# DLRM forward pass: embedding gathers, pairwise interactions and MLP layers

A Trainium2 kernel in raw Bass, and a series of changes to it. Each change is traced through the code, then its result is given.

The kernel takes 512 samples in four tiles of 128. Pool turns row numbers into 104 indirect gathers, one per tile and field, into `gathered`; it spaces them with memsets of `pace`, and in tiles 1 to 3 it holds after fields 7 and 10 until `inter_done` shows that the first or second half of the previous tile's interaction matmuls is done. TensorE transposes field pairs into the `turned` banks, ScalarE and VectorE copy them into `emb`, and one small matmul per sample writes its pairwise products into a partition quadrant of `inter`, from which `move` spreads them into `pairs`. Field and pair products accumulate in `acc`, and three more layers follow, once for the first 384 samples and once for the last tile. Every crossing between engines is ordered by an explicit semaphore count.

## The inputs

The reference program's inputs, by name, type and shape:

~~~text
r_dense: float32 [512, 13]
r_sparse_idx: int32 [512, 26]
L0_rec_emb_tables: float32 [26, 12500, 64]
L0_rec_dw1: float32 [13, 64]
L0_rec_db1: float32 [64]
L0_rec_dw2: float32 [64, 64]
L0_rec_db2: float32 [64]
L0_rec_ow1: float32 [2079, 512]
L0_rec_ob1: float32 [512]
L0_rec_ow2: float32 [512, 256]
L0_rec_ob2: float32 [256]
L0_rec_ow3: float32 [256, 128]
L0_rec_ob3: float32 [128]
L0_rec_ow4: float32 [128, 1]
L0_rec_ob4: float32 [1]
~~~

## The kernel

This version passes the check below.

~~~python
from contextlib import ExitStack
import concourse.bass as bass
from concourse import mybir
B = 512
NF = 26
V = 12500
D = 64
ND = 13
NE = NF + 1
H1, H2, H3 = 512, 256, 128
P = 128
TILES = B // P
LAST = TILES - 1
FIELD_CHUNKS = NF // 2
QUAD = 32
GROUPS = [(0, 4), (4, 8), (8, 12), (12, 13)]
NG = len(GROUPS)
SLOTS = 7
QUAD_SLOTS = [6, 6, 7, 7]
PLACES = 4 * SLOTS
DENSE_PLACE = SLOTS - 1
IDLE_PLACE = 2 * SLOTS - 1
EVEN_PLACE = 2 * SLOTS
ODD_PLACES = [0, 1, 2, 3, 7, 8, 9, 10, 4, 5, 11, 12, 27]
ONES_ROW = PLACES
CHUNKS = FIELD_CHUNKS + SLOTS
W_GROUP = 4
W_GROUPS = CHUNKS // W_GROUP
BANK_FROM = [0, P // 2, P]
EARLY = LAST * P
PACE = 256
HOLDS = [7, 10]
Z1_STEPS = [(0, 1), (1, 2), (2, 4)]
K1 = H1 // P
LAYER2_STEPS = [[(0, 0)], [(0, 1), (1, 0), (1, 1)], [(0, 2), (0, 3), (1, 2), (1, 3)]]
DENSE_X, DENSE_W1, DENSE_W2, DENSE_B1, DENSE_B2 = 0, B, B + D, B + 2 * D, B + 2 * D + 1
DENSE_COLS = B + 2 * D + 2
IDENT, OW2, OW3 = 0, P, P + 4 * H2
OW4 = OW3 + 2 * H3
OB2, OB3, OB4 = OW4 + 1, OW4 + 3, OW4 + 4
SMALL_COLS = OW4 + 5
F32 = mybir.dt.float32
I32 = mybir.dt.int32
ACT = mybir.ActivationFunctionType
ALU = mybir.AluOpType
def place(field):
    return EVEN_PLACE + field // 2 if field % 2 == 0 else ODD_PLACES[field // 2]
def build(nc, idx, tables, dense_pack, small_pack, w1, out):
    with ExitStack() as ctx:
        def sb(name, shape, dt=F32):
            return ctx.enter_context(nc.sbuf_tensor(name, shape, dt))
        def ps(name, shape):
            return ctx.enter_context(nc.psum_tensor(name, shape, F32))
        def sem(name):
            return ctx.enter_context(nc.semaphore(name))
        idx_raw = sb("idx_raw", [P, TILES, NF], I32)
        idx_wrap = sb("idx_wrap", [P, TILES, NF], I32)
        idx_pos = sb("idx_pos", [P, TILES, NF], I32)
        table_base = sb("table_base", [P, TILES, NF], I32)
        rows = sb("rows", [P, TILES, NF], I32)
        gathered = sb("gathered", [P, TILES, NF, D])
        pace = sb("pace", [P, TILES * NF, PACE], mybir.dt.uint8)
        dense_sb = sb("dense_sb", [D, DENSE_COLS])
        small = sb("small", [P, SMALL_COLS])
        dense_h = sb("dense_h", [D, B])
        dense_emb = sb("dense_emb", [D, B])
        w = sb("w", [P, CHUNKS, H1])
        emb = sb("emb", [P, B, PLACES])
        pairs = sb("pairs", [P, TILES, SLOTS, P])
        z1 = sb("z1", [P, TILES, H1])
        z1t = sb("z1t", [P, K1, B])
        z2t = sb("z2t", [P, H2 // P, B])
        z3t = sb("z3t", [P, B])
        y = sb("y", [1, B])
        ident = small[:, IDENT:IDENT + P]
        ow2 = small[:, OW2:OW2 + 4 * H2].rearrange("p (k n) -> p k n", k=4)
        ow3 = small[:, OW3:OW3 + 2 * H3].rearrange("p (k n) -> p k n", k=2)
        ow4 = small[:, OW4:OW4 + 1]
        turned = [ps(f"turned{i}", [P, 512]) for i in range(2)]
        inter = [ps(f"inter{i}", [P, 512]) for i in range(2)]
        acc = [ps(f"acc{t}", [P, H1]) for t in range(TILES)]
        dense_mm1, dense_mm2 = inter[0][0:D, :], inter[1][0:D, :]
        idx_in = sem("idx_in")
        later_idx_in = sem("later_idx_in")
        base_made = sem("base_made")
        idx_step = sem("idx_step")
        rows_ready = sem("rows_ready")
        rows_done = sem("rows_done")
        dense_in = sem("dense_in")
        small_in = sem("small_in")
        w_in = [sem(f"w_in{i}") for i in range(W_GROUPS)]
        dense_mm = sem("dense_mm")
        dense_act = sem("dense_act")
        ones_set = sem("ones_set")
        group_in = [[sem(f"group_in{t}_{g}") for g in range(NG)] for t in range(TILES)]
        gathers_held = sem("gathers_held")
        group_turned = sem("group_turned")
        kept_act = sem("kept_act")
        kept_dve = sem("kept_dve")
        dense_placed = sem("dense_placed")
        inter_done = sem("inter_done")
        moved_act = sem("moved_act")
        moved_dve = sem("moved_dve")
        acc_done = sem("acc_done")
        z1_done = sem("z1_done")
        z1_turn = sem("z1_turn")
        z1t_done = sem("z1t_done")
        z2_mm = sem("z2_mm")
        z2_act = sem("z2_act")
        z2_dve = sem("z2_dve")
        z3_mm = sem("z3_mm")
        z3_act = sem("z3_act")
        y_mm = sem("y_mm")
        y_done = sem("y_done")
        y_out = sem("y_out")
        block = ctx.enter_context(nc.Block())
        def tile_of(t):
            return slice(t * P, (t + 1) * P)
        def evens(t, g):
            c0, c1 = GROUPS[g]
            return emb[:, tile_of(t), EVEN_PLACE + c0:EVEN_PLACE + c1].rearrange("p b c -> p c b")
        def odds(t, g):
            c0, c1 = GROUPS[g]
            if g == 2:
                return emb[0:D, tile_of(t), 0:2 * SLOTS].rearrange("p b (h s) -> p h s b", s=SLOTS)[:, :, 4:6, :]
            first = ODD_PLACES[c0]
            return emb[0:D, tile_of(t), first:first + c1 - c0].rearrange("p b c -> p c b")
        def turned_odds(g):
            c0, c1 = GROUPS[g]
            bank = turned[g % 2][D:P, 0:(c1 - c0) * P]
            if g == 2:
                return bank.rearrange("p (h s b) -> p h s b", h=2, s=2)
            return bank.rearrange("p (c b) -> p c b", b=P)
        def turned_all(g):
            c0, c1 = GROUPS[g]
            return turned[g % 2][:, 0:(c1 - c0) * P].rearrange("p (c b) -> p c b", b=P)
        def move(copy, t, k, quads):
            b0, b1 = BANK_FROM[k:k + 2]
            bank = inter[k]
            for j in quads:
                for q in range(4):
                    top = QUAD_SLOTS[q]
                    src = bank[QUAD * j:QUAD * j + PLACES, 0:(b1 - b0) // 4 * PLACES] \
                        .rearrange("p (n g) -> p n g", g=PLACES)[:, :, SLOTS * q:SLOTS * q + top]
                    dst = pairs[QUAD * q:QUAD * q + PLACES, t, 0:top, b0:b1] \
                        .rearrange("p s (n j) -> p n s j", j=4)[:, :, :, j]
                    last = copy(dst, src)
            return last
        def z1_bank(t, step):
            return (inter[0], inter[1], turned[0])[step] if t == LAST else acc[t]
        @block.sync
        def _(sp):
            sp.dma_start(idx_raw[:, 0:1, :], idx[:, 0:1, :]).then_inc(idx_in, 16)
            sp.dma_start(idx_raw[:, 1:TILES, :], idx[:, 1:TILES, :]).then_inc(later_idx_in, 16)
            for g in range(W_GROUPS):
                groups = slice(g * W_GROUP, (g + 1) * W_GROUP)
                sp.dma_start(w[:, groups, :], w1[:, groups, :]).then_inc(w_in[g], 16)
            sp.wait_ge(y_done, 2)
            sp.dma_start(out, y[:]).then_inc(y_out, 16)
            sp.wait_ge(y_out, 16)
        @block.gpsimd
        def _(pool):
            nc.gpsimd.iota(table_base[:], pattern=[[0, TILES], [V, NF]], base=0,
                           channel_multiplier=0).then_inc(base_made, 1)
            pool.wait_ge(rows_ready, 1)
            for t in range(TILES):
                if t == 1:
                    pool.wait_ge(rows_done, 1)
                for g, (c0, c1) in enumerate(GROUPS):
                    for s in range(2 * c0, 2 * c1):
                        pool.indirect_dma_start(
                            out=gathered[:, t, s, :], out_offset=None, in_=tables,
                            in_offset=bass.IndirectOffsetOnAxis(ap=rows[:, t, s:s + 1], axis=0),
                        ).then_inc(group_in[t][g], 16)
                        paced = nc.gpsimd.memset(pace[:, t * NF + s, :], 0)
                        if t and s in HOLDS:
                            paced.then_inc(gathers_held, 1)
                            pool.wait_ge(inter_done, 2 * (t - 1) + HOLDS.index(s) + 1)
        @block.tensor
        def _(pe):
            pe.wait_ge(dense_in, 16)
            nc.tensor.matmul(dense_mm1, dense_sb[0:ND, DENSE_W1:DENSE_W1 + D],
                             dense_sb[0:ND, DENSE_X:DENSE_X + B], start=True, stop=True).then_inc(dense_mm, 1)
            pe.wait_ge(dense_act, 1)
            nc.tensor.matmul(dense_mm2, dense_sb[:, DENSE_W2:DENSE_W2 + D],
                             dense_h[:], start=True, stop=True).then_inc(dense_mm, 1)
            pe.wait_ge(small_in, 16)
            def turn(t, g):
                c0, c1 = GROUPS[g]
                pe.wait_ge(group_in[t][g], 2 * (c1 - c0) * 16)
                if g >= 2:
                    kept(t, g - 2)
                elif t:
                    kept(t - 1, g + 2)
                for c in range(c0, c1):
                    mm = nc.tensor.transpose(turned[g % 2][:, (c - c0) * P:(c - c0 + 1) * P],
                                             gathered[:, t, 2 * c:2 * c + 2, :].rearrange("p f d -> p (f d)"), ident)
                if t == LAST and g == NG - 1:
                    moved(t - 1)
                    mm = nc.tensor.transpose(inter[0][:, 0:P],
                                             gathered[:, t, 2 * c0:2 * c0 + 2, :].rearrange("p f d -> p (f d)"), ident)
                mm.then_inc(group_turned, 1)
            def kept(t, g):
                pe.wait_ge(kept_dve if g % 2 else kept_act, t * 2 + g // 2 + 1)
                if t == LAST and g == NG - 1:
                    pe.wait_ge(kept_act, t * 2 + 3)
            def field_products(t, g, chunks=None):
                if t == 0:
                    pe.wait_ge(w_in[g], 16)
                kept(t, g)
                for c in range(*(chunks or GROUPS[g])):
                    nc.tensor.matmul(acc[t][:], emb[:, tile_of(t), place(2 * c)], w[:, c, :],
                                     start=(c == 0), stop=False)
            def interactions(t, k):
                if k == 0:
                    if t == 0:
                        pe.wait_ge(dense_placed, 1)
                    kept(t, 2)
                    kept(t, 3)
                    if t:
                        moved(t - 1)
                if t < LAST:
                    pe.wait_ge(gathers_held, 2 * t + k + 1)
                for b in range(BANK_FROM[k], BANK_FROM[k + 1]):
                    j, n = b % 4, (b - BANK_FROM[k]) // 4
                    mm = nc.tensor.matmul(inter[k][QUAD * j:QUAD * j + PLACES, n * PLACES:(n + 1) * PLACES],
                                          emb[0:D, t * P + b, :], emb[0:D, t * P + b, :], start=True, stop=True)
                mm.then_inc(inter_done, 1)
            def moved(t):
                pe.wait_ge(moved_act, t + 1)
                pe.wait_ge(moved_dve, t + 1)
            def pair_product(t):
                if t == 0:
                    pe.wait_ge(w_in[W_GROUPS - 2], 16)
                    pe.wait_ge(w_in[W_GROUPS - 1], 16)
                moved(t)
                for s in range(SLOTS):
                    mm = nc.tensor.matmul(acc[t][:], pairs[:, t, s, :], w[:, FIELD_CHUNKS + s, :],
                                          start=False, stop=(s == SLOTS - 1))
                mm.then_inc(acc_done, 1)
            def z1_to_features(t, steps):
                for step, (k0, k1) in enumerate(steps):
                    pe.wait_ge(z1_done, t + step + 1)
                    bank = z1_bank(t, step)
                    for k in range(k0, k1):
                        mm = nc.tensor.transpose(bank[:, k * P:(k + 1) * P],
                                                 z1[:, t, k * P:(k + 1) * P], ident)
                    mm.then_inc(z1_turn, 1)
            def layer2(samples, done, steps, banks):
                n = samples.stop - samples.start
                for step, products in enumerate(steps):
                    pe.wait_ge(z1t_done, done + step + 1)
                    for m, k in products:
                        mm = nc.tensor.matmul(banks[m][:, 0:n], ow2[:, k, m * P:(m + 1) * P],
                                              z1t[:, k, samples], start=(k == 0), stop=(k == K1 - 1))
                        if k == K1 - 1:
                            mm.then_inc(z2_mm, 1)
            def layer3(samples, part, bank):
                n = samples.stop - samples.start
                pe.wait_ge(z2_act, part + 1)
                nc.tensor.matmul(bank[:, 0:n], ow3[:, 0, :], z2t[:, 0, samples], start=True, stop=False)
                pe.wait_ge(z2_dve, part + 1)
                nc.tensor.matmul(bank[:, 0:n], ow3[:, 1, :], z2t[:, 1, samples], start=False, stop=True) \
                  .then_inc(z3_mm, 1)
            def layer4(samples, part, bank):
                n = samples.stop - samples.start
                pe.wait_ge(z3_act, part + 1)
                nc.tensor.matmul(bank[0:1, 0:n], ow4, z3t[:, samples], start=True, stop=True).then_inc(y_mm, 1)
            early, late = slice(0, EARLY), slice(EARLY, B)
            at_once = [(0, K1)]
            for t in range(TILES):
                if t:
                    interactions(t - 1, 0)
                turn(t, 0)
                if t:
                    interactions(t - 1, 1)
                field_products(t, 0)
                if t:
                    pair_product(t - 1)
                    z1_to_features(t - 1, at_once)
                turn(t, 1)
                if t < LAST:
                    field_products(t, 1)
                    turn(t, 2)
                    field_products(t, 2)
                    turn(t, 3)
                    field_products(t, 3)
            layer2(early, LAST - 1, [[(m, k) for m in range(2) for k in range(K1)]], (acc[0], acc[1]))
            field_products(LAST, 1)
            layer3(early, 0, acc[2])
            layer4(early, 0, acc[0])
            turn(LAST, 2)
            turn(LAST, 3)
            c0, c1 = GROUPS[2]
            interactions(LAST, 0)
            field_products(LAST, 2, (c0, c0 + 2))
            interactions(LAST, 1)
            field_products(LAST, 2, (c0 + 2, c1))
            field_products(LAST, 3)
            pair_product(LAST)
            z1_to_features(LAST, Z1_STEPS)
            layer2(late, LAST, LAYER2_STEPS, (acc[1], acc[2]))
            layer3(late, 1, turned[1])
            layer4(late, 1, inter[0])
        @block.scalar
        def _(act):
            act.dma_start(dense_sb[:], dense_pack).then_inc(dense_in, 16)
            act.dma_start(small[:], small_pack).then_inc(small_in, 16)
            act.wait_ge(dense_in, 16)
            act.wait_ge(dense_mm, 1)
            nc.scalar.activation(dense_h[:], dense_mm1, ACT.Relu,
                                 bias=dense_sb[:, DENSE_B1:DENSE_B1 + 1]).then_inc(dense_act, 1)
            act.wait_ge(dense_mm, 2)
            nc.scalar.activation(dense_emb[:], dense_mm2, ACT.Relu,
                                 bias=dense_sb[:, DENSE_B2:DENSE_B2 + 1]).then_inc(dense_act, 1)
            act.wait_ge(small_in, 16)
            def keep(t, g):
                act.wait_ge(group_turned, t * NG + g + 1)
                nc.scalar.activation(evens(t, g), turned_all(g), ACT.Copy)
                nc.scalar.activation(odds(t, g), turned_odds(g), ACT.Copy).then_inc(kept_act, 1)
            def moves(t, k):
                act.wait_ge(inter_done, t * 2 + k + 1)
                last = move(lambda dst, src: nc.scalar.activation(dst, src, ACT.Copy), t, k, (0, 1))
                if k == 1:
                    last.then_inc(moved_act, 1)
            def z1_relu(t, steps):
                act.wait_ge(acc_done, t + 1)
                for k0, k1 in steps:
                    nc.scalar.activation(z1[:, t, k0 * P:k1 * P], acc[t][:, k0 * P:k1 * P], ACT.Relu).then_inc(z1_done, 1)
            def z2_relu(samples, part, bank):
                act.wait_ge(z2_mm, part * 2 + 1)
                nc.scalar.activation(z2t[:, 0, samples], bank[:, 0:samples.stop - samples.start], ACT.Relu,
                                     bias=small[:, OB2:OB2 + 1]).then_inc(z2_act, 1)
            def z3_relu(samples, part, bank):
                act.wait_ge(z3_mm, part + 1)
                nc.scalar.activation(z3t[:, samples], bank[:, 0:samples.stop - samples.start], ACT.Relu,
                                     bias=small[:, OB3:OB3 + 1]).then_inc(z3_act, 1)
            act.wait_ge(ones_set, 2)
            act.wait_ge(dense_act, 2)
            nc.scalar.activation(emb[0:D, :, DENSE_PLACE], dense_emb[:], ACT.Copy)
            nc.scalar.activation(pairs[0:D, :, SLOTS - 1, :], dense_emb[:].rearrange("p (t b) -> p t b", b=P),
                                 ACT.Copy).then_inc(dense_placed, 1)
            early, late = slice(0, EARLY), slice(EARLY, B)
            at_once = [(0, K1)]
            for t in range(TILES):
                if t:
                    moves(t - 1, 0)
                keep(t, 0)
                if t:
                    moves(t - 1, 1)
                    z1_relu(t - 1, at_once)
                if t == LAST:
                    z2_relu(early, 0, acc[0])
                    z3_relu(early, 0, acc[2])
                keep(t, 2)
            act.wait_ge(group_turned, TILES * NG)
            nc.scalar.activation(odds(LAST, NG - 1), inter[0][D:P, 0:P].rearrange("p (c b) -> p c b", b=P), ACT.Copy) \
              .then_inc(kept_act, 1)
            moves(LAST, 0)
            moves(LAST, 1)
            z1_relu(LAST, Z1_STEPS)
            z2_relu(late, 1, acc[1])
            z3_relu(late, 1, turned[1])
        @block.vector
        def _(dve):
            dve.wait_ge(idx_in, 16)
            def row_numbers(n, tiles, done):
                nc.vector.tensor_scalar(idx_wrap[:, tiles, :], idx_raw[:, tiles, :], 0, V, ALU.is_lt, ALU.mult) \
                  .then_inc(idx_step, 1)
                dve.wait_ge(idx_step, n + 1)
                nc.vector.scalar_tensor_tensor(idx_pos[:, tiles, :], idx_raw[:, tiles, :], -V,
                                               idx_wrap[:, tiles, :], ALU.max, ALU.add).then_inc(idx_step, 1)
                dve.wait_ge(idx_step, n + 2)
                dve.wait_ge(base_made, 1)
                nc.vector.scalar_tensor_tensor(rows[:, tiles, :], idx_pos[:, tiles, :], V - 1,
                                               table_base[:, tiles, :], ALU.min, ALU.add).then_inc(done, 1)
            row_numbers(0, slice(0, 1), rows_ready)
            dve.wait_ge(later_idx_in, 16)
            row_numbers(2, slice(1, TILES), rows_done)
            nc.vector.memset(pairs[:], 1.0).then_inc(ones_set, 1)
            nc.vector.memset(emb[:, :, IDLE_PLACE], 0.0).then_inc(ones_set, 1)
            dve.wait_ge(small_in, 16)
            def keep(t, g):
                dve.wait_ge(group_turned, t * NG + g + 1)
                nc.vector.tensor_copy(evens(t, g), turned_all(g))
                nc.vector.tensor_copy(odds(t, g), turned_odds(g)).then_inc(kept_dve, 1)
            def moves(t, k):
                dve.wait_ge(inter_done, t * 2 + k + 1)
                last = move(nc.vector.tensor_copy, t, k, (2, 3))
                if k == 1:
                    last.then_inc(moved_dve, 1)
            def z1_features(t, steps):
                for step, (k0, k1) in enumerate(steps):
                    dve.wait_ge(z1_turn, t + step + 1)
                    nc.vector.tensor_copy(z1t[:, k0:k1, tile_of(t)],
                                          z1_bank(t, step)[:, k0 * P:k1 * P].rearrange("p (k b) -> p k b", b=P)) \
                      .then_inc(z1t_done, 1)
            def z2_relu(samples, part, bank):
                dve.wait_ge(z2_mm, part * 2 + 2)
                nc.vector.tensor_scalar(z2t[:, 1, samples], bank[:, 0:samples.stop - samples.start],
                                        small[:, OB2 + 1:OB2 + 2], 0.0, ALU.add, ALU.max).then_inc(z2_dve, 1)
            def outputs(samples, part, bank):
                dve.wait_ge(y_mm, part + 1)
                nc.vector.tensor_scalar(y[:, samples], bank[0:1, 0:samples.stop - samples.start],
                                        small[0:1, OB4:OB4 + 1], None, ALU.add).then_inc(y_done, 1)
            early, late = slice(0, EARLY), slice(EARLY, B)
            at_once = [(0, K1)]
            for t in range(TILES):
                if t:
                    moves(t - 1, 0)
                    moves(t - 1, 1)
                    z1_features(t - 1, at_once)
                keep(t, 1)
                if t == LAST:
                    z2_relu(early, 0, acc[1])
                    outputs(early, 0, acc[0])
                if t < LAST:
                    keep(t, 3)
            dve.wait_ge(group_turned, TILES * NG)
            nc.vector.tensor_copy(evens(LAST, NG - 1), turned_all(NG - 1)).then_inc(kept_dve, 1)
            moves(LAST, 0)
            moves(LAST, 1)
            z1_features(LAST, Z1_STEPS)
            z2_relu(late, 1, acc[2])
            outputs(late, 1, inter[0])
def lay_out(inputs):
    import numpy as np
    def given(name):
        return np.asarray(inputs[name])
    ow1 = given("L0_rec_ow1")
    w1 = np.zeros((P, CHUNKS, H1), ow1.dtype)
    fields = ow1[D:NE * D].reshape(FIELD_CHUNKS, P, H1)
    w1[:, 0:FIELD_CHUNKS] = fields.transpose(1, 0, 2)
    places = [DENSE_PLACE, *(place(s) for s in range(NF))]
    for g in range(1, NE):
        q, slot = divmod(places[g], SLOTS)
        for f in range(g):
            pair = NE * D + f * NE - f * (f + 1) // 2 + g - f - 1
            w1[QUAD * q + places[f], FIELD_CHUNKS + slot] = ow1[pair]
    w1[0:D, CHUNKS - 1] = ow1[0:D]
    w1[ONES_ROW, FIELD_CHUNKS] = given("L0_rec_ob1")
    dense_pack = np.zeros((D, DENSE_COLS), ow1.dtype)
    dense_pack[0:ND, DENSE_X:DENSE_X + B] = given("r_dense").T
    dense_pack[0:ND, DENSE_W1:DENSE_W1 + D] = given("L0_rec_dw1")
    dense_pack[:, DENSE_W2:DENSE_W2 + D] = given("L0_rec_dw2")
    dense_pack[:, DENSE_B1] = given("L0_rec_db1")
    dense_pack[:, DENSE_B2] = given("L0_rec_db2")
    small = np.zeros((P, SMALL_COLS), ow1.dtype)
    small[:, IDENT:IDENT + P] = np.eye(P, dtype=ow1.dtype)
    small[:, OW2:OW2 + 4 * H2] = given("L0_rec_ow2").reshape(4, P, H2).transpose(1, 0, 2).reshape(P, -1)
    small[:, OW3:OW3 + 2 * H3] = given("L0_rec_ow3").reshape(2, P, H3).transpose(1, 0, 2).reshape(P, -1)
    small[:, OW4:OW4 + 1] = given("L0_rec_ow4")
    small[:, OB2:OB2 + 2] = given("L0_rec_ob2").reshape(2, P).T
    small[:, OB3] = given("L0_rec_ob3")
    small[0, OB4] = given("L0_rec_ob4")[0]
    idx = given("r_sparse_idx").reshape(TILES, P, NF).transpose(1, 0, 2)
    return {
        "idx": np.ascontiguousarray(idx),
        "tables": given("L0_rec_emb_tables").reshape(NF * V, D),
        "dense_pack": dense_pack,
        "small_pack": small,
        "w1": w1,
    }
def kernel(**inputs):
    import concourse.bacc as bacc
    from concourse.bass_utils import run_bass_kernel_spmd
    nc = bacc.Bacc("TRN2", target_bir_lowering=False, num_devices=1)
    arrays = lay_out(inputs)
    args = [nc.dram_tensor(name, a.shape, mybir.dt.from_np(a.dtype), kind="ExternalInput").ap()
            for name, a in arrays.items()]
    out = nc.dram_tensor("out", (1, B), F32, kind="ExternalOutput").ap()
    build(nc, *args, out)
    got = run_bass_kernel_spmd(nc, [arrays], core_ids=[0])
    return got.results[0]["out"].reshape(B, 1)
~~~

## The check

Each version is built for the chip and then run in the instruction-level simulator with its race detector on. The run must end, and the outputs must be finite and agree with the reference within bounds. A version can fail by a data race (a PSUM bank conflict among them), a semaphore race, a deadlock, NaN or inf, wrong values, a read of memory that it has not written, or a refusal by the build. The simulator fills memory that was never written with NaN and refuses most reads of bytes that still belong to an earlier tile.

## Change 1, to the kernel above

~~~diff
--- before.py
+++ after.py
@@ -26,9 +26,10 @@
 CHUNKS = FIELD_CHUNKS + SLOTS
 W_GROUP = 4
 W_GROUPS = CHUNKS // W_GROUP
-BANK_FROM = [0, P // 2, P]
+GROUP = P // 4
+HALF = GROUP // 2
 EARLY = LAST * P
-PACE = 256
+WINDOW = 3
 HOLDS = [7, 10]
 Z1_STEPS = [(0, 1), (1, 2), (2, 4)]
 K1 = H1 // P
@@ -59,7 +60,6 @@
         table_base = sb("table_base", [P, TILES, NF], I32)
         rows = sb("rows", [P, TILES, NF], I32)
         gathered = sb("gathered", [P, TILES, NF, D])
-        pace = sb("pace", [P, TILES * NF, PACE], mybir.dt.uint8)
         dense_sb = sb("dense_sb", [D, DENSE_COLS])
         small = sb("small", [P, SMALL_COLS])
         dense_h = sb("dense_h", [D, B])
@@ -135,16 +135,13 @@
             c0, c1 = GROUPS[g]
             return turned[g % 2][:, 0:(c1 - c0) * P].rearrange("p (c b) -> p c b", b=P)
         def move(copy, t, k, quads):
-            b0, b1 = BANK_FROM[k:k + 2]
-            bank = inter[k]
             for j in quads:
+                first = j * GROUP + k * HALF
                 for q in range(4):
                     top = QUAD_SLOTS[q]
-                    src = bank[QUAD * j:QUAD * j + PLACES, 0:(b1 - b0) // 4 * PLACES] \
-                        .rearrange("p (n g) -> p n g", g=PLACES)[:, :, SLOTS * q:SLOTS * q + top]
-                    dst = pairs[QUAD * q:QUAD * q + PLACES, t, 0:top, b0:b1] \
-                        .rearrange("p s (n j) -> p n s j", j=4)[:, :, :, j]
-                    last = copy(dst, src)
+                    src = inter[k][QUAD * j:QUAD * j + PLACES, 0:HALF * PLACES] \
+                        .rearrange("p (n g) -> p g n", g=PLACES)[:, SLOTS * q:SLOTS * q + top, :]
+                    last = copy(pairs[QUAD * q:QUAD * q + PLACES, t, 0:top, first:first + HALF], src)
             return last
         def z1_bank(t, step):
             return (inter[0], inter[1], turned[0])[step] if t == LAST else acc[t]
@@ -163,18 +160,24 @@
             nc.gpsimd.iota(table_base[:], pattern=[[0, TILES], [V, NF]], base=0,
                            channel_multiplier=0).then_inc(base_made, 1)
             pool.wait_ge(rows_ready, 1)
+            def landed(n):
+                if n >= 0:
+                    t, s = divmod(n, NF)
+                    g = s // (2 * W_GROUP)
+                    pool.wait_ge(group_in[t][g], (s - 2 * GROUPS[g][0] + 1) * 16)
             for t in range(TILES):
                 if t == 1:
                     pool.wait_ge(rows_done, 1)
                 for g, (c0, c1) in enumerate(GROUPS):
                     for s in range(2 * c0, 2 * c1):
+                        held = t > 0 and s in HOLDS
+                        landed(t * NF + s - WINDOW)
                         pool.indirect_dma_start(
                             out=gathered[:, t, s, :], out_offset=None, in_=tables,
                             in_offset=bass.IndirectOffsetOnAxis(ap=rows[:, t, s:s + 1], axis=0),
+                            engine_sem=gathers_held if held else None,
                         ).then_inc(group_in[t][g], 16)
-                        paced = nc.gpsimd.memset(pace[:, t * NF + s, :], 0)
-                        if t and s in HOLDS:
-                            paced.then_inc(gathers_held, 1)
+                        if held:
                             pool.wait_ge(inter_done, 2 * (t - 1) + HOLDS.index(s) + 1)
         @block.tensor
         def _(pe):
@@ -221,10 +224,11 @@
                         moved(t - 1)
                 if t < LAST:
                     pe.wait_ge(gathers_held, 2 * t + k + 1)
-                for b in range(BANK_FROM[k], BANK_FROM[k + 1]):
-                    j, n = b % 4, (b - BANK_FROM[k]) // 4
-                    mm = nc.tensor.matmul(inter[k][QUAD * j:QUAD * j + PLACES, n * PLACES:(n + 1) * PLACES],
-                                          emb[0:D, t * P + b, :], emb[0:D, t * P + b, :], start=True, stop=True)
+                for n in range(HALF):
+                    for j in range(4):
+                        b = t * P + j * GROUP + k * HALF + n
+                        mm = nc.tensor.matmul(inter[k][QUAD * j:QUAD * j + PLACES, n * PLACES:(n + 1) * PLACES],
+                                              emb[0:D, b, :], emb[0:D, b, :], start=True, stop=True)
                 mm.then_inc(inter_done, 1)
             def moved(t):
                 pe.wait_ge(moved_act, t + 1)
@@ -286,10 +290,13 @@
                     turn(t, 3)
                     field_products(t, 3)
             layer2(early, LAST - 1, [[(m, k) for m in range(2) for k in range(K1)]], (acc[0], acc[1]))
-            field_products(LAST, 1)
+            c0, c1 = GROUPS[1]
+            field_products(LAST, 1, (c0, c0 + 1))
             layer3(early, 0, acc[2])
+            field_products(LAST, 1, (c0 + 1, c0 + 3))
+            turn(LAST, 2)
             layer4(early, 0, acc[0])
-            turn(LAST, 2)
+            field_products(LAST, 1, (c0 + 3, c1))
             turn(LAST, 3)
             c0, c1 = GROUPS[2]
             interactions(LAST, 0)
~~~

The change drops the `pace` memsets, makes Pool wait through `landed` for the gather three places back, signals `gathers_held` through `engine_sem`, gives each quadrant contiguous samples, and interleaves the tail's tensor work. Two things are to be checked: whether each `landed` count on `group_in` can be reached only once the gather it names has landed, and whether `move` writes each product to its sample's column of `pairs`.

With `WINDOW = 3`, `landed(t * NF + s - WINDOW)` is called with -3, -2 and -1 in front of gathers 0, 1 and 2, and `if n >= 0:` skips the wait. All three are therefore issued back to back, each with `.then_inc(group_in[t][g], 16)` on `group_in[0][0]`. In front of gather 3 Pool waits for that semaphore at 16, which is meant to name gather 0, while 48 increments are outstanding. The Trainium skill, "DMA: Bandwidth & Descriptors", states that a DMA's engines finish independently and that two DMAs in flight on one semaphore fill each other's count. Gathers 1 and 2 can supply the 16, so the wait has several possible causes.

`interactions` puts sample `j * GROUP + k * HALF + n` at partition `QUAD * j`, column `n * PLACES`; `move` reads it there and writes column `first + n`. That place holds.

On a chip no gathered value would be wrong: each gather owns its slice of `gathered`, and `turn` awaits the group's full count. The check still counts this as a semaphore race.

Verdict: it fails with a semaphore race.

Result: the version failed with a semaphore race.

~~~text
SemaphoreRace: Pool (I-77) waits for semaphore $116 group_in0_0 >= 16, which can be met by Pool (I-68) (incremented it to 16) and also by Pool (I-74) (incremented it to 48): on hardware the wait may pass after either.
~~~

## Change 2, to the kernel above

~~~diff
--- before.py
+++ after.py
@@ -26,10 +26,12 @@
 CHUNKS = FIELD_CHUNKS + SLOTS
 W_GROUP = 4
 W_GROUPS = CHUNKS // W_GROUP
-BANK_FROM = [0, P // 2, P]
+GROUP = P // 4
+HALF = GROUP // 2
 EARLY = LAST * P
-PACE = 256
+PACE = 192
 HOLDS = [7, 10]
+UNPACED_FROM = 18
 Z1_STEPS = [(0, 1), (1, 2), (2, 4)]
 K1 = H1 // P
 LAYER2_STEPS = [[(0, 0)], [(0, 1), (1, 0), (1, 1)], [(0, 2), (0, 3), (1, 2), (1, 3)]]
@@ -135,16 +137,13 @@
             c0, c1 = GROUPS[g]
             return turned[g % 2][:, 0:(c1 - c0) * P].rearrange("p (c b) -> p c b", b=P)
         def move(copy, t, k, quads):
-            b0, b1 = BANK_FROM[k:k + 2]
-            bank = inter[k]
             for j in quads:
+                first = j * GROUP + k * HALF
                 for q in range(4):
                     top = QUAD_SLOTS[q]
-                    src = bank[QUAD * j:QUAD * j + PLACES, 0:(b1 - b0) // 4 * PLACES] \
-                        .rearrange("p (n g) -> p n g", g=PLACES)[:, :, SLOTS * q:SLOTS * q + top]
-                    dst = pairs[QUAD * q:QUAD * q + PLACES, t, 0:top, b0:b1] \
-                        .rearrange("p s (n j) -> p n s j", j=4)[:, :, :, j]
-                    last = copy(dst, src)
+                    src = inter[k][QUAD * j:QUAD * j + PLACES, 0:HALF * PLACES] \
+                        .rearrange("p (n g) -> p g n", g=PLACES)[:, SLOTS * q:SLOTS * q + top, :]
+                    last = copy(pairs[QUAD * q:QUAD * q + PLACES, t, 0:top, first:first + HALF], src)
             return last
         def z1_bank(t, step):
             return (inter[0], inter[1], turned[0])[step] if t == LAST else acc[t]
@@ -168,14 +167,16 @@
                     pool.wait_ge(rows_done, 1)
                 for g, (c0, c1) in enumerate(GROUPS):
                     for s in range(2 * c0, 2 * c1):
+                        held = t > 0 and s in HOLDS
                         pool.indirect_dma_start(
                             out=gathered[:, t, s, :], out_offset=None, in_=tables,
                             in_offset=bass.IndirectOffsetOnAxis(ap=rows[:, t, s:s + 1], axis=0),
+                            engine_sem=gathers_held if held else None,
                         ).then_inc(group_in[t][g], 16)
-                        paced = nc.gpsimd.memset(pace[:, t * NF + s, :], 0)
-                        if t and s in HOLDS:
-                            paced.then_inc(gathers_held, 1)
+                        if held:
                             pool.wait_ge(inter_done, 2 * (t - 1) + HOLDS.index(s) + 1)
+                        elif t < LAST or s < UNPACED_FROM:
+                            nc.gpsimd.memset(pace[:, t * NF + s, :], 0)
         @block.tensor
         def _(pe):
             pe.wait_ge(dense_in, 16)
@@ -221,10 +222,11 @@
                         moved(t - 1)
                 if t < LAST:
                     pe.wait_ge(gathers_held, 2 * t + k + 1)
-                for b in range(BANK_FROM[k], BANK_FROM[k + 1]):
-                    j, n = b % 4, (b - BANK_FROM[k]) // 4
-                    mm = nc.tensor.matmul(inter[k][QUAD * j:QUAD * j + PLACES, n * PLACES:(n + 1) * PLACES],
-                                          emb[0:D, t * P + b, :], emb[0:D, t * P + b, :], start=True, stop=True)
+                for n in range(HALF):
+                    for j in range(4):
+                        b = t * P + j * GROUP + k * HALF + n
+                        mm = nc.tensor.matmul(inter[k][QUAD * j:QUAD * j + PLACES, n * PLACES:(n + 1) * PLACES],
+                                              emb[0:D, b, :], emb[0:D, b, :], start=True, stop=True)
                 mm.then_inc(inter_done, 1)
             def moved(t):
                 pe.wait_ge(moved_act, t + 1)
@@ -286,10 +288,13 @@
                     turn(t, 3)
                     field_products(t, 3)
             layer2(early, LAST - 1, [[(m, k) for m in range(2) for k in range(K1)]], (acc[0], acc[1]))
-            field_products(LAST, 1)
+            c0, c1 = GROUPS[1]
+            field_products(LAST, 1, (c0, c0 + 1))
             layer3(early, 0, acc[2])
+            field_products(LAST, 1, (c0 + 1, c0 + 3))
+            turn(LAST, 2)
             layer4(early, 0, acc[0])
-            turn(LAST, 2)
+            field_products(LAST, 1, (c0 + 3, c1))
             turn(LAST, 3)
             c0, c1 = GROUPS[2]
             interactions(LAST, 0)
~~~

The change shortens the `pace` memsets and omits some, signals `gathers_held` through `engine_sem`, gives each quadrant of `inter` a contiguous run of samples, and interleaves the tail's tensor work. Two things are to be checked: whether `move` reads each sample's products from where `interactions` wrote them, and whether `gathers_held` reaches every count that `interactions` awaits without a cycle through `inter_done`.

`interactions` writes sample `b = t * P + j * GROUP + k * HALF + n` to `inter[k]` from partition `QUAD * j` and column `n * PLACES`, with `n` from 0 to 15. `move` reads those partitions, columns 0 to 447, as `p g n`, and writes columns `first:first + HALF` with `first = j * GROUP + k * HALF`. Element `n` reaches the column of its own sample, and 4 quadrants times 2 banks times 16 fill 128 columns.

`held` is true for fields 7 and 10 of tiles 1 to 3, so six gathers carry `engine_sem=gathers_held`; `interactions` awaits `2 * t + k + 1`, which is 1 to 6. Field 7 of tile t + 1 supplies count 2t + 1 before Pool waits for the same number of `inter_done`. `interactions(t, 0)` otherwise needs tile t and the tile before, whose gathers are all issued, and `turn(t + 1, 0)` needs fields 0 to 7. Field 10 then releases `interactions(t, 1)`.

In the tail, `layer3` precedes `turn(LAST, 2)`, as `z3_relu` precedes `keep(LAST, 2)` on ScalarE. `pace` has no reader.

Verdict: it passes the check.

Result: the version passed the check.

## Change 3, on top of change 2

~~~diff
--- before.py
+++ after.py
@@ -29,9 +29,9 @@
 GROUP = P // 4
 HALF = GROUP // 2
 EARLY = LAST * P
-PACE = 192
+ECHOES = 3
+LAG = 2
 HOLDS = [7, 10]
-UNPACED_FROM = 18
 Z1_STEPS = [(0, 1), (1, 2), (2, 4)]
 K1 = H1 // P
 LAYER2_STEPS = [[(0, 0)], [(0, 1), (1, 0), (1, 1)], [(0, 2), (0, 3), (1, 2), (1, 3)]]
@@ -61,7 +61,6 @@
         table_base = sb("table_base", [P, TILES, NF], I32)
         rows = sb("rows", [P, TILES, NF], I32)
         gathered = sb("gathered", [P, TILES, NF, D])
-        pace = sb("pace", [P, TILES * NF, PACE], mybir.dt.uint8)
         dense_sb = sb("dense_sb", [D, DENSE_COLS])
         small = sb("small", [P, SMALL_COLS])
         dense_h = sb("dense_h", [D, B])
@@ -95,7 +94,8 @@
         dense_act = sem("dense_act")
         ones_set = sem("ones_set")
         group_in = [[sem(f"group_in{t}_{g}") for g in range(NG)] for t in range(TILES)]
-        gathers_held = sem("gathers_held")
+        gathers_issued = sem("gathers_issued")
+        echo = sem("echo")
         group_turned = sem("group_turned")
         kept_act = sem("kept_act")
         kept_dve = sem("kept_dve")
@@ -154,6 +154,10 @@
             for g in range(W_GROUPS):
                 groups = slice(g * W_GROUP, (g + 1) * W_GROUP)
                 sp.dma_start(w[:, groups, :], w1[:, groups, :]).then_inc(w_in[g], 16)
+            for n in range(TILES * NF - LAG):
+                sp.wait_ge(gathers_issued, n + 1)
+                for _ in range(ECHOES):
+                    sp.sem_inc(echo, 1)
             sp.wait_ge(y_done, 2)
             sp.dma_start(out, y[:]).then_inc(y_out, 16)
             sp.wait_ge(y_out, 16)
@@ -167,16 +171,16 @@
                     pool.wait_ge(rows_done, 1)
                 for g, (c0, c1) in enumerate(GROUPS):
                     for s in range(2 * c0, 2 * c1):
-                        held = t > 0 and s in HOLDS
+                        n = t * NF + s
+                        if n >= LAG:
+                            pool.wait_ge(echo, ECHOES * (n - LAG + 1))
                         pool.indirect_dma_start(
                             out=gathered[:, t, s, :], out_offset=None, in_=tables,
                             in_offset=bass.IndirectOffsetOnAxis(ap=rows[:, t, s:s + 1], axis=0),
-                            engine_sem=gathers_held if held else None,
+                            engine_sem=gathers_issued,
                         ).then_inc(group_in[t][g], 16)
-                        if held:
+                        if t and s in HOLDS:
                             pool.wait_ge(inter_done, 2 * (t - 1) + HOLDS.index(s) + 1)
-                        elif t < LAST or s < UNPACED_FROM:
-                            nc.gpsimd.memset(pace[:, t * NF + s, :], 0)
         @block.tensor
         def _(pe):
             pe.wait_ge(dense_in, 16)
@@ -221,7 +225,7 @@
                     if t:
                         moved(t - 1)
                 if t < LAST:
-                    pe.wait_ge(gathers_held, 2 * t + k + 1)
+                    pe.wait_ge(gathers_issued, (t + 1) * NF + HOLDS[k] + 1)
                 for n in range(HALF):
                     for j in range(4):
                         b = t * P + j * GROUP + k * HALF + n
~~~

The change replaces the `pace` memsets with a handshake in which each gather increments `gathers_issued`, the sync engine answers with three increments of `echo`, and Pool waits on `echo` two gathers behind. Two things are to be checked: whether every `echo` count that Pool awaits is reached from gathers already issued, and whether the `gathers_issued` count in `interactions` names the gather after which Pool holds.

Each of the 104 gathers carries `engine_sem=gathers_issued`. In front of gather `n` Pool waits for `echo` at `ECHOES * (n - LAG + 1)`, which is 3(n - 1). The sync engine adds three after each `sp.wait_ge(gathers_issued, n + 1)`, so 3(n - 1) echoes need n - 1 gathers, and Pool has already issued n of them. The last gather, 103, needs 306, and the loop's 102 trips give 306. Only DMA starts stand in front of that loop, and `sp.wait_ge(y_done, 2)` comes after it, so every echo is given.

`interactions(t, k)` awaits `(t + 1) * NF + HOLDS[k] + 1`. Gathers count from 0, so this is the increment of field 7 or 10 of tile t + 1: 34 and 37 for tile 0, 86 and 89 for tile 2. Pool issues that gather and only then holds on `inter_done`, which the same `interactions` raises. The step between the two holds, `turn(t + 1, 0)`, reads fields 0 to 7, issued before the first. Pool alone raises `gathers_issued` and the sync engine alone raises `echo`, so each count has one source.

Verdict: it passes the check.

Result: the version passed the check.

## Change 4, to the kernel above

~~~diff
--- before.py
+++ after.py
@@ -28,7 +28,7 @@
 W_GROUPS = CHUNKS // W_GROUP
 BANK_FROM = [0, P // 2, P]
 EARLY = LAST * P
-PACE = 256
+PACE = 192
 HOLDS = [7, 10]
 Z1_STEPS = [(0, 1), (1, 2), (2, 4)]
 K1 = H1 // P
@@ -195,10 +195,6 @@
                 for c in range(c0, c1):
                     mm = nc.tensor.transpose(turned[g % 2][:, (c - c0) * P:(c - c0 + 1) * P],
                                              gathered[:, t, 2 * c:2 * c + 2, :].rearrange("p f d -> p (f d)"), ident)
-                if t == LAST and g == NG - 1:
-                    moved(t - 1)
-                    mm = nc.tensor.transpose(inter[0][:, 0:P],
-                                             gathered[:, t, 2 * c0:2 * c0 + 2, :].rearrange("p f d -> p (f d)"), ident)
                 mm.then_inc(group_turned, 1)
             def kept(t, g):
                 pe.wait_ge(kept_dve if g % 2 else kept_act, t * 2 + g // 2 + 1)
@@ -354,8 +350,7 @@
                     z3_relu(early, 0, acc[2])
                 keep(t, 2)
             act.wait_ge(group_turned, TILES * NG)
-            nc.scalar.activation(odds(LAST, NG - 1), inter[0][D:P, 0:P].rearrange("p (c b) -> p c b", b=P), ACT.Copy) \
-              .then_inc(kept_act, 1)
+            nc.scalar.activation(odds(LAST, NG - 1), turned_odds(NG - 1), ACT.Copy).then_inc(kept_act, 1)
             moves(LAST, 0)
             moves(LAST, 1)
             z1_relu(LAST, Z1_STEPS)
~~~

The change shortens the `pace` memsets, removes the second transpose of the last field chunk into `inter[0]`, and has ScalarE copy that chunk's odd rows from `turned[1]`. Two things are to be checked: whether `interactions(LAST, 0)` still waits for the moves of the tile before it overwrites `inter[0]`, and whether ScalarE's and VectorE's reads of `turned[1]` are kept apart in time.

`interactions(LAST, 0)` calls `moved(t - 1)` under `if t:`, which waits for `moved_act` and `moved_dve` at 3. `pair_product(t - 1)` has already made the same two waits earlier in TensorE's stream. Both counts follow the copies out of `inter[0]` and `inter[1]` on their engines, so the overwrite of `inter[0]` stays ordered. The smaller `pace` rows have no reader.

`turn(LAST, 3)` writes chunk 12 into `turned[1]` and raises `group_turned` to 16. VectorE waits for `TILES * NG`, which is 16, and copies `turned_all(NG - 1)`: `turned[1]`, partitions 0 to 127. ScalarE's wait in front of its copy is the same `act.wait_ge(group_turned, TILES * NG)`, and it reads `turned_odds(NG - 1)`: `turned[1]`, partitions 64 to 127.

One increment releases both engines onto one bank, and they share the quadrants 64-95 and 96-127. The Trainium skill, "PSUM — Partial Sum Buffer", says that two engines on one bank and quadrant at once raise `PSUM_COLLISION`, reads against reads included, and that colliding readers mostly get wrong data. The two reads of `turned[1]` are unordered, which is a data race.

Verdict: it fails with a data race.

Result: the version failed with a data race.

~~~text
PsumBankConflict: PSUM bank conflict (core 0): Activation READ(turned1) and the earlier DVE READ(turned1) both use PSUM bank 1, partitions 64-95, and nothing orders them: the earlier instruction is DVE instruction #76 and engine Activation is only synchronized with DVE instructions through #74. Two engines may not access one 2048-byte PSUM bank within the same 32-partition quadrant at the same time, reads included and whether or not their bytes overlap (here partitions 0-127 on DVE and 64-127 on Activation): the bank is one single-ported RAM per partition and the hardware does not arbitrate. On trn2 the NEFF runs to completion and NRT reports TRAINIUM_NC_ERROR_TYPE_PSUM_COLLISION (NRT_EXEC_COMPLETED_WITH_ERR, code 1004), a colliding read can return corrupted data and a colliding Activation or DVE write is mostly dropped; measured for every pairing of a PE write, an Activation read or write and a DVE read or write in one block, clean across quadrants and across banks. Order the two with a semaphore wait, or put them on different banks. (neuron-cc's scheduler fences such pairs, in a pass concourse does not run; Tile serializes the accesses to each PSUM bank.)
[cut]
~~~

## Change 5, on top of change 2

~~~diff
--- before.py
+++ after.py
@@ -29,9 +29,8 @@
 GROUP = P // 4
 HALF = GROUP // 2
 EARLY = LAST * P
-PACE = 192
+WINDOW = 3
 HOLDS = [7, 10]
-UNPACED_FROM = 18
 Z1_STEPS = [(0, 1), (1, 2), (2, 4)]
 K1 = H1 // P
 LAYER2_STEPS = [[(0, 0)], [(0, 1), (1, 0), (1, 1)], [(0, 2), (0, 3), (1, 2), (1, 3)]]
@@ -61,7 +60,6 @@
         table_base = sb("table_base", [P, TILES, NF], I32)
         rows = sb("rows", [P, TILES, NF], I32)
         gathered = sb("gathered", [P, TILES, NF, D])
-        pace = sb("pace", [P, TILES * NF, PACE], mybir.dt.uint8)
         dense_sb = sb("dense_sb", [D, DENSE_COLS])
         small = sb("small", [P, SMALL_COLS])
         dense_h = sb("dense_h", [D, B])
@@ -94,7 +92,7 @@
         dense_mm = sem("dense_mm")
         dense_act = sem("dense_act")
         ones_set = sem("ones_set")
-        group_in = [[sem(f"group_in{t}_{g}") for g in range(NG)] for t in range(TILES)]
+        rows_in = [sem(f"rows_in{i}") for i in range(WINDOW)]
         gathers_held = sem("gathers_held")
         group_turned = sem("group_turned")
         kept_act = sem("kept_act")
@@ -165,18 +163,18 @@
             for t in range(TILES):
                 if t == 1:
                     pool.wait_ge(rows_done, 1)
-                for g, (c0, c1) in enumerate(GROUPS):
-                    for s in range(2 * c0, 2 * c1):
-                        held = t > 0 and s in HOLDS
-                        pool.indirect_dma_start(
-                            out=gathered[:, t, s, :], out_offset=None, in_=tables,
-                            in_offset=bass.IndirectOffsetOnAxis(ap=rows[:, t, s:s + 1], axis=0),
-                            engine_sem=gathers_held if held else None,
-                        ).then_inc(group_in[t][g], 16)
-                        if held:
-                            pool.wait_ge(inter_done, 2 * (t - 1) + HOLDS.index(s) + 1)
-                        elif t < LAST or s < UNPACED_FROM:
-                            nc.gpsimd.memset(pace[:, t * NF + s, :], 0)
+                for s in range(NF):
+                    held = t > 0 and s in HOLDS
+                    turn, i = divmod(t * NF + s, WINDOW)
+                    if turn:
+                        pool.wait_ge(rows_in[i], turn * 16)
+                    pool.indirect_dma_start(
+                        out=gathered[:, t, s, :], out_offset=None, in_=tables,
+                        in_offset=bass.IndirectOffsetOnAxis(ap=rows[:, t, s:s + 1], axis=0),
+                        engine_sem=gathers_held if held else None,
+                    ).then_inc(rows_in[i], 16)
+                    if held:
+                        pool.wait_ge(inter_done, 2 * (t - 1) + HOLDS.index(s) + 1)
         @block.tensor
         def _(pe):
             pe.wait_ge(dense_in, 16)
@@ -188,7 +186,9 @@
             pe.wait_ge(small_in, 16)
             def turn(t, g):
                 c0, c1 = GROUPS[g]
-                pe.wait_ge(group_in[t][g], 2 * (c1 - c0) * 16)
+                gathers = t * NF + 2 * c1
+                for i in range(WINDOW):
+                    pe.wait_ge(rows_in[i], (gathers - i + WINDOW - 1) // WINDOW * 16)
                 if g >= 2:
                     kept(t, g - 2)
                 elif t:
~~~

The change removes the `pace` memsets and replaces the `group_in` semaphores with three `rows_in` semaphores used in rotation, each gather waiting for the earlier gathers on its own semaphore. Two things are to be checked: whether the three `rows_in` counts awaited in `turn` cover every gather of the group it reads, and whether each `rows_in` semaphore has at most one gather in flight.

Gathers are numbered `t * NF + s`, and number n uses semaphore n modulo 3. `turn` sets `gathers = t * NF + 2 * c1`, the number issued up to the end of its group, and awaits `(gathers - i + WINDOW - 1) // WINDOW * 16`, the share of semaphore `i`. For the first group 8 gathers split as 3, 3 and 2; for the last, 104 split as 35, 35 and 34. The three waits together cover every gather of the group and all before it.

In front of gather n Pool runs `pool.wait_ge(rows_in[i], turn * 16)`, where `turn` is n // 3, the number of earlier gathers on that semaphore. The next one is issued only after all their increments, so one gather at most is in flight on each. A count of 16m is reached by the m-th gather alone, which makes TensorE's waits exact as well.

The holds close no circle. After field 7 Pool has raised `gathers_held` and issued fields 0 to 7, all that `interactions(t - 1, 0)` and `turn(t, 0)` ask of that tile. Field 10 then serves `interactions(t - 1, 1)`.

Verdict: it passes the check.

Result: the version passed the check.
